# A change to a kernel

A Trainium2 kernel in raw Bass. Each change is traced through the code before it is run; then its result is given, and at the end why.

## The inputs

From the reference program:

~~~python
kernel_name = 'mk_recurrent_d1_jaxref_r4_699e76'
~~~

The reference program's inputs, by name, type and shape:

~~~text
L0_attn_x: float32 [4, 512, 512]
L0_attn_wq: float32 [2048, 512]
L0_attn_wk: float32 [512, 512]
L0_attn_wv: float32 [512, 512]
L0_attn_wo: float32 [512, 2048]
L0_ffn_gate_w: float32 [512, 1536]
L0_ffn_up_w: float32 [512, 1536]
L0_ffn_down_w: float32 [1536, 512]
L0_ffn_gate_scale: float32 [1536]
L0_ffn_up_scale: float32 [1536]
L0_ffn_down_scale: float32 [512]
~~~

## The kernel

This version passes the check below. Parts that the changes do not touch are left out, as marked.

~~~python
from contextlib import ExitStack
import concourse.bass as bass
from concourse import mybir
F32 = mybir.dt.float32
F32R = mybir.dt.float32r
I32 = mybir.dt.int32
ALU = mybir.AluOpType
ACT = mybir.ActivationFunctionType
P = 128
NB, S, D = 4, 512, 512
H, HKV, DH = 16, 4, 128
FF = 1536
EPS = 1e-5
KT = D // P
TT = S // P
MT = FF // P
NG = HKV
# ... lines 18 to 31 stand in the diff
PARTS = 3
NPARTS = MT * PARTS
WRING = 6
MRING = 3
MLEAD = MRING - 1
LN_AT = {(0, m): TT + m // 3 for m in (2, 5, 8, 10)} | {(1, m): 2 * TT + m for m in range(2 * TT)}
TRING = 3
QK = 1 + HG
# ... lines 40 to 46 stand in the diff
        def sb(name, shape, dt=F32, scope=ctx):
            return scope.enter_context(nc.sbuf_tensor(name, shape, dt))
# ... lines 49 to 54 stand in the diff
        x_sb = sb("x_sb", [P, 2, TT, D], scope=early)
        magic = sb("magic", [P, MRING, KT * P], scope=early)
        early_end = nc.sbuf_base
        early.close()
        aw = sb("aw", [P, 2, PT, KT, P], F32R)
        rope = sb("rope", [P, 2, S])
        assert nc.sbuf_base >= early_end
        mlp = ExitStack()
        xn123 = sb("xn123", [P, NB - 1, 2, KT, S], F32R, scope=mlp)
        gu_w = sb("gu_w", [P, MT, 3, KT, P], F32R, scope=mlp)
        fz = sb("fz", [P, 2, S], scope=mlp)
        fsplit = sb("fsplit", [P, FRING, 2, S], F32R, scope=mlp)
        gout = sb("gout", [P, KT, S], scope=mlp)
        scale_sb = sb("scale_sb", [P, 2 * MT + KT], scope=mlp)
        stats = sb("stats", [P, TT, 6], scope=mlp)
        mv = sb("mv", [P, TT, 2], scope=mlp)
        rs = sb("rs", [P, 6, TT], scope=mlp)
        rstd = sb("rstd", [P, NB, TT], scope=mlp)
        nmr = sb("nmr", [P, NB, TT], scope=mlp)
# ... lines 74 to 99 stand in the diff
            return xn123[:, tb - 1, part, k, :]
        x0_in = [sem(f"x0_in{i}") for i in range(TT)]; x_in = [sem("x_in0"), sem("x_in1")]; w_in = [sem(f"w_in{i}") for i in range(WRING)]; const_in = sem("const_in"); ident_sem = sem("ident_sem")
        stats_d = sem("stats_d"); var_d = sem("var_d"); pow_c = sem("pow_c"); pow_d = sem("pow_d"); newton = sem("newton")
        rstd_d = sem("rstd_d")
        normed = sem("normed"); ln_t = sem("ln_t"); ln_hi = sem("ln_hi"); ln_lo = sem("ln_lo")
        k_exp = sem("k_exp"); k_made = sem("k_made"); k_added = sem("k_added"); w_ready = sem("w_ready")
        gu_done = sem("gu_done"); silu_d = sem("silu_d"); f_d = sem("f_d"); f_hi = sem("f_hi"); f_lo = sem("f_lo")
# ... lines 107 to 118 stand in the diff
        def ln_ps(i):
            return down_ps[i] if i < TT else bank[7]
        def run_steps(eng, step):
            def group(g, final):
                step(g * NB, g, 0, start=True, final=final)
                with eng.Fori(1, NB - 1) as b:
                    step(b + g * NB, g, b, final=final)
                step(g * NB + (NB - 1), g, NB - 1, edge=not final, final=final, last=final)
            with eng.Fori(0, NG - 1) as g:
                group(g, False)
            group(NG - 1, True)
        @block.sync
        def _(sp):
            def load_x(tb):
                sp.dma_start(x_sb[:, tb % 2], x_nat[tb]).then_inc(x_in[tb % 2], 16)
            def load_w(q):
                if q >= WRING:
                    sp.wait_ge(w_ready, q - WRING + 1)
                sp.dma_start(stage[:, q % WRING, :], mlp_w[q // PARTS, :, q % PARTS, :]).then_inc(w_in[q % WRING], 16)
            def spill_xn(tb):
                sp.wait_ge(ln_lo, TT * (tb + 1))
                src = xn0[:] if tb == 0 else xn123[:, tb - 1]
                sp.dma_start(xn_dram[tb], src.bitcast(F32)).then_inc(xn_out, 16)
            def store_gates(tb):
                for d in range(KT):
                    sp.wait_ge(gate_d, tb * KT + d + 1)
                    sp.dma_start(g_dram[d, :, bass.ts(tb, S)], gout[:, d, :]).then_inc(gate_out, 16)
            for j in range(TT):
                sp.dma_start(x_sb[:, 0, j, :], x_nat[0, :, j, :]).then_inc(x0_in[j], 16)
            sp.dma_start(ident[:], ident_in).then_inc(ident_sem, 16)
# ... lines 149 to 154 stand in the diff
                if q == 8:
                    sp.wait_ge(ln_t, TT)
                    load_x(2)
                if q == 10:
                    spill_xn(0)
            spill_xn(1)
            load_x(3)
# ... lines 162 to 167 stand in the diff
            load_aw(0)
            sp.dma_start(rope[:], rope_tab).then_inc(rope_in, 16)
            store_gates(1)
# ... lines 171 to 181 stand in the diff
            def load_fin(b, u):
                sp.dma_start(fin_in[:, u % FINR, 0, :], x_t[u, :, bass.ts(b, S)]).then_inc(fin_ld[u % FINR], 16)
                sp.dma_start(fin_in[:, u % FINR, 1, :], g_dram[u, :, bass.ts(b, S)]).then_inc(fin_ld[u % FINR], 16)
            def group(g, final):
# ... lines 186 to 194 stand in the diff
                        sp.wait_ge(ow_lo, g * HG + HG)
                        sp.dma_start(stage[:], attn_w[g + 1]).then_inc(aw_in, 16)
                    if b == NB - 1 and not final:
                        sp.wait_ge(aw_lo, g * PT + 2 * PT)
                        sp.dma_start(stage[:, 0:HG, :], out_w[g + 1]).then_inc(ow_in, 16)
                    if not (final and b >= NB - 2):
                        load_xn(n + 1, (b + 2) % NB)
                    if final:
                        for u in range(KT):
                            sp.wait_ge(fin_d, b * KT + u + 1)
                            sp.dma_start(out[u, :, bass.ts(b, S)], fin[:, u % 2, :]).then_inc(stored[u % 2], 16)
                            if u + FINR < KT:
                                load_fin(b, u + FINR)
# ... lines 208 to 211 left out
            for parity in range(2):
                sp.wait_ge(stored[parity], 8 * KT * NB)
        @block.scalar
        def _(act):
# ... lines 216 to 220 left out
            def norm_hi(i):
# ... lines 222 to 224 left out
                act.copy(dst, ln_ps(i)[:].rearrange("p (k c) -> p k c", k=KT)).then_inc(ln_hi, 1)
            def silu_gate(tb, m):
                act.wait_ge(gu_done, tb * (2 * MT) + 2 * m + 1)
                if m >= 2 or not (isinstance(tb, int) and tb == 0):
                    act.wait_ge(f_lo, tb * MT + m - 1)
                act.activation(fz[:, m % 2, :], gu_ps[(2 * m) % 3][:], ACT.Silu,
                               scale=scale_sb[:, m:m + 1]).then_inc(silu_d, 1)
            def fuse_hi(tb, m):
                act.wait_ge(f_d, tb * MT + m + 1)
                if m >= FRING or not (isinstance(tb, int) and tb == 0):
                    act.wait_ge(down_d, tb * MT + m - FRING + 1)
                act.copy(fsplit[:, m % FRING, 0, :], fz[:, m % 2, :]).then_inc(f_hi, 1)
            def gates(tb):
                act.wait_ge(down_d, tb * MT + MT)
                if not (isinstance(tb, int) and tb == 0):
                    act.wait_ge(gate_out, tb * (16 * KT))
                for d in range(KT):
                    act.activation(gout[:, d, :], down_ps[d][:], ACT.Silu,
                                   scale=scale_sb[:, 2 * MT + d:2 * MT + d + 1]).then_inc(gate_d, 1)
# ... lines 244 to 259 left out
            def aw_split_hi(g, t):
                act.wait_ge(aw_in, g * 16 + 16)
                act.copy(aw[:, 0, t, :, :], stage[:, t, :]).then_inc(aw_hi, 1)
            def ow_split_hi(g, h):
                act.wait_ge(ow_in, g * 16 + 16)
                if h == 0:
                    if_later(act, g, lambda: act.wait_ge(out_d, g * (NB * KT)))
                act.copy(ow[:, 0, h, :], stage[:, h, :]).then_inc(ow_hi, 1)
            with act.Fori(2, NB) as tb:
                for m in range(MT):
                    silu_gate(tb, m)
                    fuse_hi(tb, m)
                    if m == FLAG - 1:
                        gates(tb - 1)
            for t in range(2):
                aw_split_hi(0, t)
# ... lines 276 to 281 stand in the diff
                act.wait_ge(qk_sum, n * QK + r + 1)
                if not first:
                    act.wait_ge(score_d, n * NBL)
                dst = k_r[:, 0, :] if r == 0 else q_r[:, 0, r - 1, :]
                act.copy(dst, rot1[:, r % RRING, :]).then_inc(qk_hi, 1)
            def turn(n, r):
                first = isinstance(n, int) and n == 0
# ... lines 289 to 291 left out
                if r >= RRING:
                    act.wait_ge(qk_sum, n * QK + r - RRING + 1)
                elif r == 0 and not first:
                    act.wait_ge(qk_sum, n * QK)
                act.copy(rot2[0:ROT, r % RRING, :], ps[ROT:, :])
                act.copy(rot2[ROT:, r % RRING, :], ps[0:ROT, :]).then_inc(turned, 1)
            def copy_vt(n):
                act.wait_ge(proj_d, n * PT + 2)
                if not (isinstance(n, int) and n == 0):
                    act.wait_ge(vt_d, n)
                act.copy(vt_sb[:], proj_ps[1][:]).then_inc(vt_copied, 1)
# ... lines 303 to 310 stand in the diff
                    for other in beside.get(r, ()):
                        other()
                    turn(n, r)
# ... lines 314 to 360 stand in the diff
            def mean_var(tb):
                if tb >= 1:
                    dve.wait_ge(x_in[tb % 2], 16 * ((tb + 1) // 2))
                if tb >= 1:
                    dve.wait_ge(rstd_d, tb)
# ... lines 366 to 374 left out
            def inv_std(tb):
                dve.wait_ge(pow_d, tb + 1)
                c = 9 * tb + 4
                dve.tensor_tensor(rs[:, 3, :], rs[:, 2, :], rs[:, 2, :], ALU.mult).then_inc(newton, 1)
                dve.wait_ge(newton, c + 1)
                dve.tensor_tensor(rs[:, 4, :], rs[:, 3, :], rs[:, 0, :], ALU.mult).then_inc(newton, 1)
                dve.wait_ge(newton, c + 2)
                dve.tensor_scalar(rs[:, 5, :], rs[:, 4, :], -0.5, 1.5, ALU.mult, ALU.add).then_inc(newton, 1)
                dve.wait_ge(newton, c + 3)
                dve.tensor_tensor(rstd[:, tb, :], rs[:, 5, :], rs[:, 2, :], ALU.mult).then_inc(newton, 1)
                dve.wait_ge(newton, c + 4)
                dve.tensor_tensor(rs[:, 3, :], mv[:, :, 0], rstd[:, tb, :], ALU.mult).then_inc(newton, 1)
                dve.wait_ge(newton, c + 5)
                dve.tensor_scalar(nmr[:, tb, :], rs[:, 3, :], -1.0, None, ALU.mult).then_inc(rstd_d, 1)
            def norm_lo(i):
# ... lines 390 to 394 left out
                dve.tensor_tensor(lo, ln_ps(i)[:].rearrange("p (k c) -> p k c", k=KT), hi.bitcast(F32),
                                  ALU.subtract).then_inc(ln_lo, 1)
            def w_magic(q):
# ... lines 398 to 403 left out
                dve.tensor_scalar(magic[:, q % MRING, :], magic[:, q % MRING, :], F8_SCALE, F8_FLOOR,
                                  ALU.mult, ALU.max).then_inc(k_made, 1)
            def w_round(q):
                dve.wait_ge(k_added, q + 1)
                dve.tensor_tensor(gu_w[:, q // PARTS, q % PARTS, :, :],
                                  stage[:, q % WRING, :].rearrange("p (k c) -> p k c", k=KT),
                                  magic[:, q % MRING, :].rearrange("p (k c) -> p k c", k=KT),
                                  ALU.subtract).then_inc(w_ready, 1)
            def fuse(tb, m):
                dve.wait_ge(gu_done, tb * (2 * MT) + 2 * m + 2)
                dve.wait_ge(silu_d, tb * MT + m + 1)
                dve.scalar_tensor_tensor(out=fz[:, m % 2, :], in0=gu_ps[(2 * m + 1) % 3][:],
                                         scalar=scale_sb[:, MT + m:MT + m + 1], in1=fz[:, m % 2, :],
                                         op0=ALU.mult, op1=ALU.mult).then_inc(f_d, 1)
# ... lines 418 to 445 left out
            def aw_split_lo(g, t):
                dve.wait_ge(aw_hi, g * PT + t + 1)
                dve.tensor_tensor(aw[:, 1, t, :, :],
                                  stage[:, t, :].rearrange("p (k c) -> p k c", k=KT),
                                  aw[:, 0, t, :, :].bitcast(F32), ALU.subtract).then_inc(aw_lo, 1)
            def ow_split_lo(g, h):
                dve.wait_ge(ow_hi, g * HG + h + 1)
                dve.tensor_tensor(ow[:, 1, h, :], stage[:, h, :], ow[:, 0, h, :].bitcast(F32),
                                  ALU.subtract).then_inc(ow_lo, 1)
            with dve.Fori(2, NB) as tb:
                for m in range(MT):
                    fuse(tb, m)
            for t in range(PT):
                aw_split_lo(0, t)
# ... lines 460 to 473 stand in the diff
            def qk_rest(n, r):
                dve.wait_ge(qk_hi, n * QK + r + 1)
                dst, hi = (k_r[:, 1, :], k_r[:, 0, :]) if r == 0 else (q_r[:, 1, r - 1, :], q_r[:, 0, r - 1, :])
                dve.tensor_tensor(dst, rot1[:, r % RRING, :], hi.bitcast(F32), ALU.subtract).then_inc(qk_lo, 1)
            def v_rest(n):
# ... lines 479 to 506 stand in the diff
            def finish(n, b, u):
                accumulate(n, b, u)
                dve.wait_ge(acc_d, n * KT + KT + u + 1)
                loads = len(range(u % FINR, KT, FINR))
                dve.wait_ge(fin_ld[u % FINR], b * (32 * loads) + (u // FINR + 1) * 32)
                dve.tensor_tensor(fin_in[:, u % FINR, 1, :], acc[:, b, u, :], fin_in[:, u % FINR, 1, :],
                                  ALU.mult).then_inc(fin_p, 1)
# ... lines 514 to 516 left out
                else:
                    if_later(dve, b, lambda: dve.wait_ge(stored[u % 2], b * (KT // 2) * 16))
                dve.tensor_tensor(fin[:, u % 2, :], fin_in[:, u % FINR, 1, :], fin_in[:, u % FINR, 0, :],
                                  ALU.add).then_inc(fin_d, 1)
            def step(n, g, b, start=False, edge=False, final=False, last=False):
                for t in range(HEAD, NBL):
# ... lines 523 to 547 stand in the diff
                        finish(n, b, u)
# ... lines 549 to 556 stand in the diff
            dve.sem_inc(acc_d, KT)
            run_steps(dve, step)
        @block.gpsimd
        def _(pool):
            pool.memset(rs[:, 1, :], -0.5).then_inc(pow_c, 1)
# ... lines 562 to 571 left out
            def fuse_rest(tb, m):
                pool.wait_ge(f_hi, tb * MT + m + 1)
                pool.tensor_tensor(fsplit[:, m % FRING, 1, :], fz[:, m % 2, :], fsplit[:, m % FRING, 0, :].bitcast(F32),
                                   ALU.subtract).then_inc(f_lo, 1)
# ... lines 576 to 578 left out
            for tb in range(2):
                for m in range(MT):
# ... lines 581 to 585 left out
                    if (tb, m) in ((0, 10), (1, 1)):
                        power(2 + tb)
                    fuse_rest(tb, m)
            with pool.Fori(2, NB) as tb:
                for m in range(MT):
# ... lines 591 to 616 stand in the diff
            def products(dst, pairs, start=True, stop=True):
                for x, (a, b) in enumerate(pairs):
                    last = pe.matmul(dst, a, b, start=start and x == 0, stop=stop and x == len(pairs) - 1)
                return last
            def ln_transpose(i):
# ... lines 622 to 624 left out
                for k in range(KT):
                    last = pe.transpose(ln_ps(i)[:, bass.ts(k, P)], x_sb[:, i // TT % 2, i % TT, bass.ts(k, P)], ident[:])
                last.then_inc(ln_t, 1)
            def gate_up(tb, m, s):
                q = 2 * m + s
                first = isinstance(tb, int) and tb == 0
                if not first or q >= 3:
                    was = q - 3
                    pe.wait_ge(f_d if was % 2 else silu_d, tb * MT + was // 2 + 1)
                products(gu_ps[q % 3][:], [(gu_w[:, m, s, k, :], xn_tb(tb, part, k))
                                           for part in range(2) for k in range(KT)]).then_inc(gu_done, 1)
            def down(tb, m):
                pe.wait_ge(f_lo, tb * MT + m + 1)
# ... lines 638 to 643 left out
                for d in range(KT):
                    last = products(down_ps[d][:], [(gu_w[:, m, 2, d, :], fsplit[:, m % FRING, part, :]) for part in range(2)],
                                    start=(m == 0), stop=(m == MT - 1))
                last.then_inc(down_d, 1)
# ... lines 648 to 666 left out
            with pe.Fori(2, NB) as tb:
                for m in range(MT):
# ... lines 669 to 672 left out
                    else:
                        down(tb - 1, m - FLAG + MT)
            SPLIT = [(0, 0), (0, 1), (1, 0)]
            def project(n, tile, g_edge=None):
                first = isinstance(n, int) and n == 0
                if g_edge is not None:
                    pe.wait_ge(aw_lo, g_edge * PT + tile + 1)
                if tile == 0 and not first:
                    pe.wait_ge(xn_in, n * 16)
# ... lines 682 to 688 stand in the diff
                                            for a, c in SPLIT for k in range(KT)]).then_inc(proj_d, 1)
# ... lines 690 to 725 stand in the diff
                elif u == 1:
                    if not last:
                        pe.wait_ge(rot_d, n * QK + QK + 2)
                elif u == 2:
                    if not last:
                        pe.wait_ge(rot_d, n * QK + 2 * QK)
                else:
                    pe.wait_ge(acc_d, n * KT + KT + 1)
                products(out_ps[u][:], [(ow[:, a, h, bass.ts(u, P)], o_r[:, c, h, :])
                                        for h in range(HG) for a, c in SPLIT]).then_inc(out_d, 1)
            def step(n, g, b, start=False, edge=False, final=False, last=False):
                g_edge = g + 1 if edge else None
                for t in range(HEAD, NBL + LAG):
                    if t < NBL:
                        scores(n, t)
                    if t == NBL and not last:
                        project(n + 1, 0, g_edge)
# ... lines 743 to 754 stand in the diff
            pe.wait_ge(f_d, NB * MT - 1)
            down(NB - 1, MT - 2)
            project(0, 0, 0)
            down(NB - 1, MT - 1)
            pe.wait_ge(silu_d, NB * MT)
            pe.wait_ge(f_d, NB * MT)
# ... lines 761 to 766 stand in the diff
def if_later(eng, n, wait):
    if not isinstance(n, int) or n > 0:
        wait()
def _constants():
    import numpy as np
    f = np.float32
    inv = f(1.0) / np.power(f(10000.0), np.arange(0, DH, 2, dtype=f) / f(DH)).astype(f)
    angle = (np.arange(S, dtype=f)[:, None] * inv[None, :]).astype(f).T.astype(np.float64)
    cos, sin = np.cos(angle), np.sin(angle)
# ... lines 776 to 785 stand in the diff
    import concourse.bacc as bacc
    from concourse.bass_utils import run_bass_kernel_spmd
    c = np.ascontiguousarray
    x = np.asarray(L0_attn_x)
    x_nat = c(x.reshape(NB, TT, P, D).transpose(0, 2, 1, 3))
    x_t = c(x.reshape(NB * S, KT, P).transpose(1, 2, 0))
    wq = np.asarray(L0_attn_wq).reshape(NG, HG, DH, KT, P)
    wk = np.asarray(L0_attn_wk).reshape(NG, 1, DH, KT, P)
    wv = np.asarray(L0_attn_wv).reshape(NG, 1, DH, KT, P)
    attn_w = c(np.concatenate([wk, wv, wq], axis=1).transpose(0, 4, 1, 3, 2).reshape(NG, P, PT, KT * P))
    out_w = c(np.asarray(L0_attn_wo).reshape(D, NG, HG, P).transpose(1, 3, 2, 0))
    gu = [np.asarray(w).reshape(KT, P, MT, P).transpose(2, 1, 0, 3) for w in (L0_ffn_gate_w, L0_ffn_up_w)]
    dw = np.asarray(L0_ffn_down_w).reshape(MT, P, KT, P)
# ... lines 799 to 807 stand in the diff
    attention_mlp_kernel(nc, *args, out)
    r = run_bass_kernel_spmd(nc, [{f"in_{k}": a for k, a in arrays.items()}], core_ids=[0])
    got = r.results[0]["out_t"]
    return got.reshape(D, NB, S).transpose(1, 2, 0)
~~~

## The check

Each version is built for the chip and then run in the instruction-level simulator with its race detector on. The run must end, and the outputs must be finite and agree with the reference within bounds. A version can fail by a data race, a semaphore race, a deadlock, NaN or inf, wrong values, a read of memory that it has not written, or a refusal by the build. The simulator fills memory that was never written with NaN and refuses most reads of bytes that still belong to an earlier tile. The race detector takes semaphore waits and drains, with what follows from them, as order. Queue order serves between TensorE's matmuls and transposes, except in the row-tile case below; on another engine it does not order a compute instruction's write after an earlier compute instruction's read, whatever the distance. It also counts as data races, when nothing orders them, two engines on one PSUM bank and 32-partition quadrant, reads included; two matmuls from different row tiles of one tiling mode into one bank and quadrant; and two Pool instructions in which different Q7 cores both read or both write the same 16 partitions, the cores being counted from each operand's start partition. A wait on an engine's compute instruction covers its earlier compute instructions. Most reads of SBUF or PSUM bytes last written under another tensor's name are refused, padding included.

## Change 1, to the kernel above

~~~diff
--- before.py
+++ after.py
@@ -18,14 +18,24 @@
 HG = H // HKV
 PT = 2 + HG
 ROT = DH // 2
-BLOCKS = [(i, j) for i in range(TT) for j in range(i + 1)]
+HALF = S // 2
+BLOCKS = [(3, 0, HG, 3, 1), (2, 0, 2, 2, 2), (2, 2, 2, 2, 2), (0, 0, HG, 1, 1), (1, 0, HG, 1, 1), (0, 0, HG, 0, 1)]
 NBL = len(BLOCKS)
-LAST = [max(t for t, (i, _) in enumerate(BLOCKS) if i == q) for q in range(TT)]
+OTILES = [(slice(0, 2), slice(HALF, S)), (slice(2, 4), slice(HALF, S)),
+          (slice(0, HG), slice(P, 2 * P)), (slice(0, HG), slice(0, P))]
+ODONE = [1, 2, 4, 5]
+OF_BLOCK = [None, 0, 1, 2, 2, 3]
+NOT = len(OTILES)
 LAG = 3
-SRING = 4
+VD = HALF // P
+QD = HG // 2
+SC = VD + QD
+NEL = SC + NBL
+NDEC = VD + NBL
+SRING = 5
 HEAD = 3
 RRING = 3
-AW_AT = (3, 5, 7, 9)
+AW_AT = (3, 4, 5)
 FINR = 3
 FLAG = 2
 FRING = FLAG + 1
@@ -40,7 +50,7 @@
 EXP_MASK = 0x7F800000
 F8_SCALE = 1.5 * 2.0**20
 F8_FLOOR = 1.5 * 2.0**14
-def attention_mlp_kernel(nc, x_nat, x_t, attn_w, out_w, mlp_w, scales, rope_tab, decay_tab, ident_in, out):
+def attention_mlp_kernel(nc, x_nat, x_t, attn_w, out_w, mlp_w, scales, rope_tab, decay_tab, q_decay_tab, k_decay_tab, ident_in, out):
     ctx = ExitStack()
     with ctx:
         sem = lambda name: ctx.enter_context(nc.semaphore(name))
@@ -49,6 +59,7 @@
         xn_dram = nc.dram_tensor("xn_split", (NB, P, 2, KT, S), F32, kind="Internal").ap()
         g_dram = nc.dram_tensor("mlp_gate", (KT, P, NB * S), F32, kind="Internal").ap()
         ident = sb("ident", [P, P])
+        k_decay = sb("k_decay", [P, NG, VD, HG])
         xn0 = sb("xn0", [P, 2, KT, S], F32R)
         stage = sb("stage", [P, WRING, KT * P])
         early = ExitStack()
@@ -74,26 +85,30 @@
         mlp.close()
         q_r = sb("q_r", [P, 2, HG, S], F32R)
         k_r = sb("k_r", [P, 2, S], F32R)
+        kn_r = sb("kn_r", [P, 2, VD, DH], F32R)
         v_r = sb("v_r", [P, 2, TT, DH], F32R)
         ow = sb("ow", [P, 2, HG, D], F32R)
-        s_sb = sb("s_sb", [P, TRING, HG, P])
         vt_sb = sb("vt_sb", [P, S])
+        d_sb = sb("d_sb", [P, SRING, S])
+        d_r = sb("d_r", [P, SRING, 2, S], F32R)
+        o_r = sb("o_r", [P, 2, HG, S], F32R)
         acc = sb("acc", [P, NB, KT, S])
-        o_r = sb("o_r", [P, 2, HG, S], F32R)
-        s_r = sb("s_r", [P, SRING, 2, HG, P], F32R)
-        decay = sb("decay", [P, TT, HG, P])
         rot1 = sb("rot1", [P, RRING, S])
         rot2 = sb("rot2", [P, RRING, S])
-        fin_in = sb("fin_in", [P, FINR, 2, S])
+        st_r = sb("st_r", [P, 2, HG, DH], F32R)
+        decay = sb("decay", [P, HG, 2, P])
+        q_decay = sb("q_decay", [P, HG, HALF])
         fin = sb("fin", [P, 2, S])
+        fin_in = stage[:].rearrange("p (r t) s -> p r t s", t=2)
         bank = [ctx.enter_context(nc.psum_tensor(f"bank{i}", [P, 512], F32)) for i in range(8)]
         down_ps = bank[0:4]
         gu_ps = bank[4:7]
         sc_ps = bank[0:3]
-        o_ps = [bank[3], bank[6]]
+        o_ps = [bank[3], bank[6], bank[7], bank[3]]
+        inter_ps = o_ps[0:2]
         proj_ps = [bank[4], bank[5], bank[0], bank[1], bank[2], bank[4]]
         out_ps = [bank[5], bank[0], bank[4], bank[5]]
-        vt_ps = bank[7]
+        vt_ps, kt_ps, st_ps = bank[6], bank[7], bank[3]
         def xn_tb(tb, part, k):
             if isinstance(tb, int) and tb == 0:
                 return xn0[:, part, k, :]
@@ -107,12 +122,14 @@
         down_d = sem("down_d"); gate_d = sem("gate_d"); gate_out = sem("gate_out"); xn_out = sem("xn_out")
         aw_in = sem("aw_in"); aw_hi = sem("aw_hi"); aw_lo = sem("aw_lo")
         ow_in = sem("ow_in"); ow_hi = sem("ow_hi"); ow_lo = sem("ow_lo")
-        rope_in = sem("rope_in"); decay_in = sem("decay_in"); xn_in = sem("xn_in")
+        rope_in = sem("rope_in"); decay_in = sem("decay_in"); k_decay_in = sem("k_decay_in"); xn_in = sem("xn_in")
         zeroed = sem("zeroed")
         proj_d = sem("proj_d"); turned = sem("turned"); rot_d = sem("rot_d"); qk_sum = sem("qk_sum"); qk_hi = sem("qk_hi"); qk_lo = sem("qk_lo")
         vt_copied = sem("vt_copied"); vt_d = sem("vt_d"); v_hi = sem("v_hi"); v_lo = sem("v_lo")
-        score_d = sem("score_d"); decayed = sem("decayed"); s_hi = sem("s_hi"); s_lo = sem("s_lo")
-        pv_d = sem("pv_d"); o_hi = sem("o_hi"); o_lo = sem("o_lo")
+        kt_d = sem("kt_d"); kn_hi = sem("kn_hi"); kn_lo = sem("kn_lo")
+        st_hi = sem("st_hi"); st_lo = sem("st_lo");
+        score_d = sem("score_d"); decayed = sem("decayed"); q_decayed = sem("q_decayed"); d_hi = sem("d_hi"); d_lo = sem("d_lo")
+        d_used = sem("d_used"); o_hi = sem("o_hi"); o_lo = sem("o_lo")
         out_d = sem("out_d"); acc_d = sem("acc_d")
         fin_ld = [sem(f"fin_ld{i}") for i in range(FINR)]; fin_p = sem("fin_p"); fin_d = sem("fin_d"); stored = [sem("stored0"), sem("stored1")]
         block = ctx.enter_context(nc.Block())
@@ -149,6 +166,7 @@
             for q in range(3):
                 load_w(q)
             sp.dma_start(scale_sb[:], scales).then_inc(const_in, 16)
+            sp.dma_start(k_decay[:], k_decay_tab).then_inc(k_decay_in, 16)
             load_x(1)
             for q in range(3, NPARTS):
                 load_w(q)
@@ -162,6 +180,9 @@
             spill_xn(2)
             store_gates(0)
             spill_xn(3)
+            def load_decay(g):
+                sp.dma_start(decay[:], decay_tab[g]).then_inc(decay_in, 16)
+                sp.dma_start(q_decay[:], q_decay_tab[g]).then_inc(decay_in, 16)
             def load_aw(g):
                 sp.dma_start(stage[:], attn_w[g]).then_inc(aw_in, 16)
             sp.wait_ge(w_ready, NPARTS)
@@ -171,11 +192,11 @@
             with sp.Fori(2, NB) as tb:
                 store_gates(tb)
             sp.wait_ge(down_d, NB * MT)
-            sp.dma_start(decay[:], decay_tab[0]).then_inc(decay_in, 16)
+            sp.wait_ge(gate_out, 16 * KT * NB)
+            load_decay(0)
             sp.wait_ge(aw_lo, PT)
             sp.dma_start(stage[:, 0:HG, :], out_w[0]).then_inc(ow_in, 16)
             sp.wait_ge(xn_out, 16 * NB)
-            sp.wait_ge(gate_out, 16 * KT * NB)
             def load_xn(n, b):
                 sp.wait_ge(proj_d, n * PT + PT)
                 sp.dma_start(xn0[:].bitcast(F32), xn_dram[b]).then_inc(xn_in, 16)
@@ -186,9 +207,11 @@
                 for b in range(NB):
                     n = g * NB + b
                     if b == NB - 1 and not final:
-                        sp.wait_ge(decayed, n * NBL + NBL)
-                        sp.dma_start(decay[:], decay_tab[g + 1]).then_inc(decay_in, 16)
+                        sp.wait_ge(decayed, n * NDEC + NDEC)
+                        load_decay(g + 1)
                     if final:
+                        if b == 0:
+                            sp.wait_ge(ow_lo, g * HG + HG)
                         for u in range(FINR):
                             load_fin(b, u)
                     if b == 0 and not final:
@@ -276,6 +299,7 @@
             gates(NB - 1)
             for t in range(2, PT):
                 aw_split_hi(0, t)
+            act.wait_ge(down_d, NB * MT)
             act.wait_ge(xn_out, 16 * NB)
             def qk_round(n, r):
                 first = isinstance(n, int) and n == 0
@@ -303,8 +327,26 @@
             def v_round(n):
                 act.wait_ge(vt_d, n + 1)
                 if not (isinstance(n, int) and n == 0):
-                    act.wait_ge(pv_d, n * NBL)
+                    act.wait_ge(d_used, n * NEL)
                 act.copy(v_r[:, 0, :, :], vt_ps[:].rearrange("p (t e) -> p t e", t=TT)).then_inc(v_hi, 1)
+            def kn_round(n):
+                act.wait_ge(kt_d, n + 1)
+                act.copy(kn_r[:, 0, :, :], kt_ps[:, 0:HALF].rearrange("p (t e) -> p t e", t=VD)).then_inc(kn_hi, 1)
+            def st_round(n):
+                act.wait_ge(d_used, n * NEL + VD)
+                if isinstance(n, int) and n == 0:
+                    act.wait_ge(gate_out, 16 * KT * NB)
+                act.copy(st_r[:, 0, :, :], st_ps[:].rearrange("p (h e) -> p h e", h=HG)).then_inc(st_hi, 1)
+            def decayed_round(n, e):
+                if VD <= e < SC:
+                    act.wait_ge(q_decayed, n * HG + 2 * (e - VD) + 2)
+                else:
+                    act.wait_ge(decayed, n * NDEC + (e if e < VD else e - QD) + 1)
+                if e >= SRING:
+                    act.wait_ge(d_used, n * NEL + e - SRING + 1)
+                else:
+                    if_later(act, n, lambda: act.wait_ge(d_used, n * NEL + (e - SRING + 1)))
+                act.copy(d_r[:, e % SRING, 0, :], d_sb[:, e % SRING, :]).then_inc(d_hi, 1)
             def projections(n, beside={}):
                 copy_vt(n)
                 for r in range(1, QK):
@@ -314,47 +356,45 @@
                     qk_round(n, r - 1)
                     if r == 2:
                         v_round(n)
+                        kn_round(n)
+                    if r == 3:
+                        for e in range(VD):
+                            decayed_round(n, e)
+                decayed_round(n, VD)
                 qk_round(n, QK - 1)
+                decayed_round(n, VD + 1)
+                st_round(n)
             def o_round(n, i):
-                act.wait_ge(pv_d, n * NBL + LAST[i] + 1)
+                act.wait_ge(d_used, n * NEL + SC + ODONE[i] + 1)
                 if not (isinstance(n, int) and n == 0) and i == 0:
                     act.wait_ge(out_d, n * KT)
-                act.copy(o_r[:, 0, :, bass.ts(i, P)],
-                         o_ps[i % 2][:].rearrange("p (h c) -> p h c", h=HG)).then_inc(o_hi, 1)
-            def score_round(n, t):
-                act.wait_ge(decayed, n * NBL + t + 1)
-                if t >= SRING:
-                    act.wait_ge(pv_d, n * NBL + t - SRING + 1)
-                elif t == 0:
-                    if_later(act, n, lambda: act.wait_ge(pv_d, n * NBL))
-                act.copy(s_r[:, t % SRING, 0, :, :], s_sb[:, t % TRING, :, :]).then_inc(s_hi, 1)
+                hs, qs = OTILES[i]
+                act.copy(o_r[:, 0, hs, qs], o_ps[i][:].rearrange("p (h c) -> p h c", h=hs.stop - hs.start)).then_inc(o_hi, 1)
             def step(n, g, b, start=False, edge=False, final=False, last=False):
                 for t in range(HEAD, NBL):
-                    score_round(n, t)
+                    decayed_round(n, SC + t)
                     if edge and t in AW_AT:
                         aw_split_hi(g + 1, AW_AT.index(t))
-                    for i in range(TT):
-                        if t == LAST[i] + LAG + 1:
-                            o_round(n, i)
+                for i in range(2):
+                    o_round(n, i)
                 if not last:
                     turn(n + 1, 0)
-                for i in range(TT):
-                    if LAST[i] + LAG + 1 >= NBL:
-                        o_round(n, i)
+                for i in range(2, NOT):
+                    o_round(n, i)
                 if last:
                     return
                 beside = {}
                 if edge:
-                    beside = {r: [lambda t=t: aw_split_hi(g + 1, t)] for r, t in ((1, 4), (2, 5))}
+                    beside = {r: [lambda t=t: aw_split_hi(g + 1, t)] for r, t in ((1, 3), (2, 4), (3, 5))}
                 if start:
                     beside = {r: [lambda h=r - 1: ow_split_hi(g, h)] for r in range(1, QK)}
                 projections(n + 1, beside)
                 for t in range(HEAD):
-                    score_round(n + 1, t)
+                    decayed_round(n + 1, SC + t)
             turn(0, 0)
             projections(0)
             for t in range(HEAD):
-                score_round(0, t)
+                decayed_round(0, SC + t)
             run_steps(act, step)
         @block.vector
         def _(dve):
@@ -460,14 +500,20 @@
             dve.wait_ge(down_d, NB * MT)
             dve.wait_ge(xn_out, 16 * NB)
             dve.wait_ge(rope_in, 16)
+            dve.wait_ge(k_decay_in, 16)
             def rotate(n, r):
                 first = isinstance(n, int) and n == 0
                 tile = 0 if r == 0 else r + 1
                 dve.wait_ge(turned, n * QK + r + 1)
                 if r >= RRING:
                     dve.wait_ge(qk_lo, n * QK + r - RRING + 1)
+                    if r == RRING:
+                        dve.wait_ge(kt_d, n + 1)
+                    else:
+                        dve.wait_ge(q_decayed, n * HG + r - RRING)
                 elif r == 0 and not first:
                     dve.wait_ge(qk_lo, n * QK)
+                    dve.wait_ge(q_decayed, n * HG)
                 dve.tensor_tensor(rot1[:, r % RRING, :], proj_ps[tile][:], rope[:, 0, :], ALU.mult)
                 dve.tensor_tensor(rot2[:, r % RRING, :], rot2[:, r % RRING, :], rope[:, 1, :],
                                   ALU.mult).then_inc(rot_d, 1)
@@ -479,28 +525,60 @@
                 dve.wait_ge(v_hi, n + 1)
                 dve.tensor_tensor(v_r[:, 1, :, :], vt_ps[:].rearrange("p (t e) -> p t e", t=TT),
                                   v_r[:, 0, :, :].bitcast(F32), ALU.subtract).then_inc(v_lo, 1)
-            def projections(n, beside={}):
+            def v_decay(n, g, j):
+                if_later(dve, n, lambda: dve.wait_ge(d_lo, n * NEL + (j - SRING + 1)))
+                dve.tensor_tensor(d_sb[:, j, :].rearrange("p (h e) -> p h e", h=HG),
+                                  vt_ps[:, bass.ts(j, P)].unsqueeze(1).broadcast_to([P, HG, DH]),
+                                  k_decay[:, g, j, :].unsqueeze(2).broadcast_to([P, HG, DH]), ALU.mult).then_inc(decayed, 1)
+            def q_decay_head(n, h):
+                e = VD + h // 2
+                if h % 2 == 0:
+                    if_later(dve, n, lambda: dve.wait_ge(d_lo, n * NEL + (e - SRING + 1)))
+                dve.tensor_tensor(d_sb[:, e, bass.ts(h % 2, HALF)], rot1[:, (h + 1) % RRING, HALF:S],
+                                  q_decay[:, h, :], ALU.mult).then_inc(q_decayed, 1)
+            def kn_rest(n):
+                dve.wait_ge(kn_hi, n + 1)
+                dve.tensor_tensor(kn_r[:, 1, :, :], kt_ps[:, 0:HALF].rearrange("p (t e) -> p t e", t=VD),
+                                  kn_r[:, 0, :, :].bitcast(F32), ALU.subtract).then_inc(kn_lo, 1)
+            def st_rest(n):
+                dve.wait_ge(st_hi, n + 1)
+                dve.tensor_tensor(st_r[:, 1, :, :], st_ps[:].rearrange("p (h e) -> p h e", h=HG),
+                                  st_r[:, 0, :, :].bitcast(F32), ALU.subtract).then_inc(st_lo, 1)
+            def projections(n, g, tables=None, beside={}):
                 for r in range(1, QK):
+                    if r == 2:
+                        if tables is not None:
+                            dve.wait_ge(decay_in, tables * 32 + 32)
                     for other in beside.get(r, ()):
                         other()
                     rotate(n, r)
                     qk_rest(n, r - 1)
                     if r == 2:
                         v_rest(n)
+                        for j in range(VD):
+                            v_decay(n, g, j)
+                        kn_rest(n)
+                    if r >= 2:
+                        q_decay_head(n, r - 2)
                 qk_rest(n, QK - 1)
+                q_decay_head(n, HG - 1)
+                st_rest(n)
             def decay_block(n, t):
-                i, j = BLOCKS[t]
+                j, h0, nh, i0, ni = BLOCKS[t]
+                e = SC + t
                 dve.wait_ge(score_d, n * NBL + t + 1)
-                if t >= TRING:
-                    dve.wait_ge(s_lo, n * NBL + t - TRING + 1)
-                elif t == 0:
-                    if_later(dve, n, lambda: dve.wait_ge(s_lo, n * NBL))
-                dve.tensor_tensor(s_sb[:, t % TRING, :, :], sc_ps[t % TRING][:].rearrange("p (h c) -> p h c", h=HG),
-                                  decay[:, i - j, :, :], ALU.mult).then_inc(decayed, 1)
+                if e >= SRING:
+                    dve.wait_ge(d_lo, n * NEL + e - SRING + 1)
+                else:
+                    if_later(dve, n, lambda: dve.wait_ge(d_lo, n * NEL + (e - SRING + 1)))
+                by_head = lambda ap: ap.rearrange("p (h i c) -> p h i c", h=nh, i=ni)
+                dve.tensor_tensor(by_head(d_sb[:, e % SRING, :]), by_head(sc_ps[t % TRING][:]),
+                                  decay[:, h0:h0 + nh, i0 - j:i0 - j + ni, :], ALU.mult).then_inc(decayed, 1)
             def o_rest(n, i):
-                dve.wait_ge(o_hi, n * TT + i + 1)
-                dve.tensor_tensor(o_r[:, 1, :, bass.ts(i, P)], o_ps[i % 2][:].rearrange("p (h c) -> p h c", h=HG),
-                                  o_r[:, 0, :, bass.ts(i, P)].bitcast(F32), ALU.subtract).then_inc(o_lo, 1)
+                dve.wait_ge(o_hi, n * NOT + i + 1)
+                hs, qs = OTILES[i]
+                dve.tensor_tensor(o_r[:, 1, hs, qs], o_ps[i][:].rearrange("p (h c) -> p h c", h=hs.stop - hs.start),
+                                  o_r[:, 0, hs, qs].bitcast(F32), ALU.subtract).then_inc(o_lo, 1)
             def accumulate(n, b, u):
                 dve.wait_ge(out_d, n * KT + u + 1)
                 dve.tensor_tensor(acc[:, b, u, :], out_ps[u][:], acc[:, b, u, :], ALU.add).then_inc(acc_d, 1)
@@ -523,25 +601,21 @@
                     decay_block(n, t)
                     if edge and t in AW_AT:
                         aw_split_lo(g + 1, AW_AT.index(t))
-                    for i in range(TT):
-                        if t == LAST[i] + LAG + 1:
-                            o_rest(n, i)
+                for i in range(2):
+                    o_rest(n, i)
                 if not last:
                     rotate(n + 1, 0)
-                for i in range(TT):
-                    if LAST[i] + LAG + 1 >= NBL:
-                        o_rest(n, i)
+                for i in range(2, NOT):
+                    o_rest(n, i)
                 if not last:
                     beside = {}
                     if edge:
-                        beside = {r: [lambda t=t: aw_split_lo(g + 1, t)] for r, t in ((1, 4), (2, 5))}
+                        beside = {r: [lambda t=t: aw_split_lo(g + 1, t)] for r, t in ((1, 3), (2, 4), (3, 5))}
                     if start:
                         beside = {r: [lambda h=r - 1: ow_split_lo(g, h)] for r in range(1, QK)}
-                    projections(n + 1, beside)
+                    projections(n + 1, g + 1 if edge else g, g + 1 if edge else None, beside)
                 for u in range(KT):
                     if u == KT - 1 and not last:
-                        if edge:
-                            dve.wait_ge(decay_in, g * 16 + 32)
                         for t in range(HEAD):
                             decay_block(n + 1, t)
                     if final:
@@ -549,8 +623,7 @@
                     else:
                         accumulate(n, b, u)
             rotate(0, 0)
-            projections(0)
-            dve.wait_ge(decay_in, 16)
+            projections(0, 0, 0)
             for t in range(HEAD):
                 decay_block(0, t)
             dve.wait_ge(zeroed, 1)
@@ -591,26 +664,31 @@
                     fuse_rest(tb, m)
             pool.wait_ge(down_d, NB * MT)
             pool.memset(acc[:], 0.0).then_inc(zeroed, 1)
+            def decayed_rest(n, e):
+                pool.wait_ge(d_hi, n * NEL + e + 1)
+                pool.tensor_tensor(d_r[:, e % SRING, 1, :], d_sb[:, e % SRING, :],
+                                   d_r[:, e % SRING, 0, :].bitcast(F32), ALU.subtract).then_inc(d_lo, 1)
             def projections(n):
                 for r in range(QK):
                     pool.wait_ge(rot_d, n * QK + r + 1)
                     pool.tensor_tensor(rot1[:, r % RRING, :], rot1[:, r % RRING, :], rot2[:, r % RRING, :],
                                        ALU.add).then_inc(qk_sum, 1)
-            def score_rest(n, t):
-                pool.wait_ge(s_hi, n * NBL + t + 1)
-                pool.tensor_tensor(s_r[:, t % SRING, 1, :, :], s_sb[:, t % TRING, :, :],
-                                   s_r[:, t % SRING, 0, :, :].bitcast(F32), ALU.subtract).then_inc(s_lo, 1)
+                    if r == 3:
+                        for e in range(VD):
+                            decayed_rest(n, e)
+                for e in range(VD, SC):
+                    decayed_rest(n, e)
             def step(n, g, b, start=False, edge=False, final=False, last=False):
                 for t in range(HEAD, NBL):
-                    score_rest(n, t)
+                    decayed_rest(n, SC + t)
                 if last:
                     return
                 projections(n + 1)
                 for t in range(HEAD):
-                    score_rest(n + 1, t)
+                    decayed_rest(n + 1, SC + t)
             projections(0)
             for t in range(HEAD):
-                score_rest(0, t)
+                decayed_rest(0, SC + t)
             run_steps(pool, step)
         @block.tensor
         def _(pe):
@@ -682,7 +760,7 @@
                 if tile < 2 and not first:
                     pe.wait_ge(acc_d, (n - 1) * KT + 3 + tile)
                 elif 2 <= tile < PT - 1 and not first:
-                    pe.wait_ge(decayed, n * NBL)
+                    pe.wait_ge(decayed, n * NDEC)
                 elif tile == PT - 1:
                     pe.wait_ge(rot_d, n * QK + 1)
                 products(proj_ps[tile][:], [(aw[:, a, tile, k, :], xn0[:, c, k, :])
@@ -690,36 +768,67 @@
             def transpose_v(n):
                 pe.wait_ge(vt_copied, n + 1)
                 if not (isinstance(n, int) and n == 0):
-                    pe.wait_ge(v_lo, n)
+                    pe.wait_ge(o_lo, (n - 1) * NOT + 2)
                 for j in range(TT):
                     last = pe.transpose(vt_ps[:, bass.ts(j, P)], vt_sb[:, bass.ts(j, P)], ident[:])
                 last.then_inc(vt_d, 1)
-            def projections(n, g_edge=None, skip_first=False):
+            def transpose_k(n):
+                pe.wait_ge(qk_sum, n * QK + 1)
+                if not (isinstance(n, int) and n == 0):
+                    pe.wait_ge(o_lo, (n - 1) * NOT + 3)
+                for j in range(VD):
+                    last = pe.transpose(kt_ps[:, bass.ts(j, P)], rot1[:, 0, bass.ts(j, P)], ident[:])
+                last.then_inc(kt_d, 1)
+            def state(n):
+                pe.wait_ge(kn_lo, n + 1)
+                if_later(pe, n, lambda: pe.wait_ge(o_lo, n * NOT))
+                for j in range(VD):
+                    pe.wait_ge(d_lo, n * NEL + j + 1)
+                    products(st_ps[:], [(kn_r[:, a, j, :], d_r[:, j, c, :]) for a, c in SPLIT],
+                                    start=(j == 0), stop=(j == VD - 1)).then_inc(d_used, 1)
+            def inter(n):
+                pe.wait_ge(st_lo, n + 1)
+                pe.wait_ge(decayed, n * NDEC + VD)
+                for x in range(QD):
+                    pe.wait_ge(d_lo, n * NEL + VD + x + 1)
+                    tile = inter_ps[x][:].rearrange("p (h c) -> p h c", h=2)
+                    for h in range(2):
+                        last = products(tile[:, h, :], [(st_r[:, a, 2 * x + h, :], d_r[:, VD + x, c, bass.ts(h, HALF)])
+                                                        for a, c in SPLIT], start=(h == 0), stop=False)
+                    last.then_inc(d_used, 1)
+            def projections(n, g_edge=None, skip_first=1):
                 for tile in range(skip_first, PT):
                     project(n, tile, g_edge)
                     if tile == 3:
                         transpose_v(n)
+                        transpose_k(n)
+                state(n)
             def scores(n, t):
-                i, j = BLOCKS[t]
+                j, h0, nh, i0, ni = BLOCKS[t]
                 if t >= TRING:
-                    pe.wait_ge(decayed, n * NBL + t - TRING + 1)
+                    pe.wait_ge(decayed, n * NDEC + VD + t - TRING + 1)
                 elif t == 0:
                     pe.wait_ge(qk_lo, n * QK + QK)
                     if_later(pe, n, lambda: pe.wait_ge(acc_d, n * KT + 2))
-                products(sc_ps[t % TRING][:], [(k_r[:, a, bass.ts(j, P)], q_r[:, c, :, bass.ts(i, P)])
+                products(sc_ps[t % TRING][:], [(k_r[:, a, bass.ts(j, P)], q_r[:, c, h0:h0 + nh, i0 * P:(i0 + ni) * P])
                                                for a, c in SPLIT]).then_inc(score_d, 1)
             def times_v(n, t):
-                i, j = BLOCKS[t]
+                j, h0, nh, i0, ni = BLOCKS[t]
+                e = SC + t
+                pairs = lambda cols: [(v_r[:, a, j, :], d_r[:, e % SRING, c, cols]) for a, c in SPLIT]
                 if t == 0:
                     pe.wait_ge(v_lo, n + 1)
-                if j == 0:
-                    if i >= 2:
-                        pe.wait_ge(o_lo, n * TT + i - 1)
-                    elif i == 0:
-                        if_later(pe, n, lambda: pe.wait_ge(o_lo, n * TT))
-                pe.wait_ge(s_lo, n * NBL + t + 1)
-                products(o_ps[i % 2][:], [(v_r[:, a, j, :], s_r[:, t % SRING, c, :, :]) for a, c in SPLIT],
-                         start=(j == 0), stop=(j == i)).then_inc(pv_d, 1)
+                if t == NBL - 1:
+                    pe.wait_ge(o_lo, n * NOT + 1)
+                pe.wait_ge(d_lo, n * NEL + e + 1)
+                if t == 0:
+                    for x in range(2):
+                        tile = o_ps[x][:].rearrange("p (h c) -> p h c", h=2)[:, :, P:HALF]
+                        last = products(tile, pairs(slice(x * HALF, (x + 1) * HALF)), start=False, stop=False)
+                    last.then_inc(d_used, 1)
+                else:
+                    x = OF_BLOCK[t]
+                    products(o_ps[x][:], pairs(slice(0, S)), start=t in (3, 5), stop=t in ODONE).then_inc(d_used, 1)
             def out_projection(n, g, u, last):
                 if u == 0:
                     pe.wait_ge(acc_d, n * KT + KT) if last else pe.wait_ge(vt_copied, n + 2)
@@ -743,12 +852,13 @@
                     if t >= LAG:
                         times_v(n, t - LAG)
                 if not last:
-                    projections(n + 1, g_edge, skip_first=True)
-                pe.wait_ge(o_lo, n * TT + TT)
+                    projections(n + 1, g_edge)
+                pe.wait_ge(o_lo, n * NOT + NOT)
                 if start:
                     pe.wait_ge(ow_lo, g * HG + HG)
                 for u in range(KT):
                     if u == KT - 1 and not last:
+                        inter(n + 1)
                         for t in range(HEAD):
                             scores(n + 1, t)
                     out_projection(n, g, u, last)
@@ -761,6 +871,7 @@
             project(0, 1, 0)
             pe.wait_ge(gate_d, NB * KT)
             projections(0, 0, skip_first=2)
+            inter(0)
             for t in range(HEAD):
                 scores(0, t)
             run_steps(pe, step)
@@ -776,10 +887,14 @@
     rope = np.stack([np.concatenate([cos, cos]), np.concatenate([-sin, sin])], axis=1).astype(f)
     lam = np.exp2(-8.0 * np.arange(1, H + 1, dtype=np.float64) / H)
     j = np.arange(P)[:, None, None]
-    dist = P * np.arange(TT)[None, :, None] + np.arange(P)[None, None, :] - j
+    dist = P * np.arange(2)[None, :, None] + np.arange(P)[None, None, :] - j
     table = np.where(dist >= 0, np.exp(-lam[:, None, None, None] * np.maximum(dist, 0)), 0.0)
-    decay = table.reshape(NG, HG, P, TT, P).transpose(0, 2, 3, 1, 4).astype(f)
-    return rope, np.ascontiguousarray(decay), np.eye(P, dtype=f)
+    decay = table.reshape(NG, HG, P, 2, P).transpose(0, 2, 1, 3, 4).astype(f)
+    q_decay = np.exp(-lam[:, None] * np.arange(1, HALF + 1)).reshape(NG, 1, HG, HALF)
+    q_decay = np.broadcast_to(q_decay, (NG, P, HG, HALF)).astype(f)
+    k_decay = np.exp(-lam[:, None] * np.arange(HALF - 1, -1, -1)).reshape(NG, HG, VD, P).transpose(3, 0, 2, 1).astype(f)
+    c = np.ascontiguousarray
+    return rope, c(decay), c(q_decay), c(k_decay), np.eye(P, dtype=f)
 def kernel(L0_attn_x, L0_attn_wq, L0_attn_wk, L0_attn_wv, L0_attn_wo, L0_ffn_gate_w, L0_ffn_up_w, L0_ffn_down_w,
            L0_ffn_gate_scale, L0_ffn_up_scale, L0_ffn_down_scale):
     import numpy as np
@@ -799,9 +914,9 @@
     mlp_w = c(np.stack(gu + [dw], axis=2).reshape(MT, P, PARTS, KT * P))
     scales = c(np.concatenate([np.asarray(L0_ffn_gate_scale).reshape(MT, P), np.asarray(L0_ffn_up_scale).reshape(MT, P),
                                np.asarray(L0_ffn_down_scale).reshape(KT, P)]).T)
-    rope, decay, ident = _constants()
+    rope, decay, q_decay, k_decay, ident = _constants()
     arrays = {"x_nat": x_nat, "x_t": x_t, "attn_w": attn_w, "out_w": out_w, "mlp_w": mlp_w, "scales": scales,
-              "rope": rope, "decay": decay, "ident": ident}
+              "rope": rope, "decay": decay, "q_decay": q_decay, "k_decay": k_decay, "ident": ident}
     nc = bacc.Bacc("TRN2", target_bir_lowering=False, num_devices=1)
     args = [nc.dram_tensor(f"in_{k}", a.shape, F32, kind="ExternalInput").ap() for k, a in arrays.items()]
     out = nc.dram_tensor("out_t", (KT, P, NB * S), F32, kind="ExternalOutput").ap()
~~~

### Trace

1. The diff, in order.
   - Constants: `BLOCKS` becomes 6 tuples, `SC`=4, `NEL`=10, `NDEC`=8, `SRING`=5, `AW_AT`=(3,4,5).
   - Signature and `k_decay`: two new tables, one new SBUF tensor.
   - Buffers: `kn_r`, `d_sb`, `d_r`, `st_r` and `q_decay` are new, `s_sb` and `s_r` are gone, `decay` shrinks, and `fin_in` becomes a view of `stage`.
   - PSUM: `o_ps` is banks 3,6,7,3; `vt_ps` 6, `kt_ps` 7, `st_ps` 3.
   - Semaphores: `d_hi`/`d_lo`/`d_used`, `q_decayed`, `kt_d`, `kn_*`, `st_*`, `k_decay_in`.
   - SP: `load_decay`, with the `gate_out` wait moved ahead, and an `ow_lo` wait before `load_fin`.
   - ACT, DVE, Pool and PE: a state path is added for keys 0-255 against queries 256-511.
   - Host: the tables are rebuilt.

2. SBUF, bytes per partition. Base: ident 512, k_decay 128, xn0 16384, stage 12288, aw 24576, rope 4096 = 57984. After `mlp.close()`: q_r 16384, k_r 4096, kn_r 2048, v_r 4096, ow 16384, vt_sb 2048, d_sb 10240, d_r 20480, o_r 16384, acc 32768, rot1 6144, rot2 6144, st_r 4096, decay 4096, q_decay 4096, fin 4096 = 153600. The total is 211584. The Trainium skill's SBUF page gives about 208 KiB usable, so about 1,200 bytes remain. The mlp phase totals about 205,900. It fits, narrowly.

3. Which mlp bytes do the new buffers cover? Offsets: xn123 0-49152, gu_w to 122880, fz to 126976, fsplit to 139264, gout to 147456, then scale_sb and the statistics.
   - rot2 (131072-137216) lies on fsplit, which PE reads. ACT writes rot2 after the new `act.wait_ge(down_d, NB * MT)`.
   - st_r (137216-141312) touches fsplit and gout. `st_round(0)` waits `gate_out` 16*KT*NB.
   - decay and q_decay lie on gout, scale_sb and the statistics. SP waits `gate_out` before `load_decay(0)`, and the stores follow every `gates` activation.
   - d_sb and rot1 are written by DVE after `down_d` and `xn_out`.

4. Ring counts. Elements e=0,1 are v, 2,3 are q, 4..9 are blocks; since 10 is a multiple of 5, the slot is e%5 in every n. At n=1, `v_decay` j=0 waits `d_lo` 10+0-4=6, which is e=5 of n=0, slot 0. Block e=4 waits 10, and e=9 waits 10+5, the rest of e=4. ACT uses the same numbers on `d_used`. PE increments `d_used` 2 (state) + 2 (inter) + 6 (times_v) = 10, in element order. `decayed` rises 2+6=8, and block e=4 waits for count e-QD+1=3, which is right. `q_decayed` waits for 2 and 4, both halves of a slot.

5. rot1 has new readers. `transpose_k` reads slot 0; `rotate` r=3 reuses it after `kt_d` n+1. `q_decay_head(0)` reads slot 1; r=4 waits `q_decayed` n*4+1. The next r=0 waits `q_decayed` n*4, which covers slots 0, 1 and 2. Is the Pool add visible to `q_decay_head`? Head h follows `qk_rest(n, h+1)`, whose `qk_hi` follows `qk_sum`. Yes.

6. PSUM.
   - Bank 6: `transpose_v` waits `o_lo` (n-1)*4+2, tile 1 drained. `inter` writes bank 6 after `decayed` n*8+2, which covers `v_rest` and `v_decay`; `v_round` comes before through `v_hi`.
   - Bank 7: `transpose_k` waits `o_lo` (n-1)*4+3. times_v(3) comes after `state`, which waited `kn_lo`.
   - Bank 3: `state` waits `o_lo` n*4, `inter` waits `st_lo`, times_v(5) waits `o_lo` n*4+1, the drain of tile 0.
   - Banks 0-2: scores t>=3 wait `decayed` n*8+2+t-2, the block that held the bank.

   Every handover is ordered.

7. Written bits in `inter`: head 0 has start=True, clearing the whole bank; head 1 has start=False and finds clear bits in its 256 columns, so it overwrites and then adds. The Trainium skill's PSUM page allows this for disjoint columns. times_v(0) adds into columns 128-255 of each head with bits set, and t=1,2 add into the full tile. Tiles 2 and 3 start at t=3 and t=5. No partial sum is lost.

8. Could the engines block each other?
   - In projections(n), PE does tiles 1-3, `transpose_v`, `transpose_k` (needs `qk_sum` n*5+1, from the earlier rotate 0), tiles 4 and 5, then `state`.
   - ACT at r=2 does v_round and kn_round; at r=3 decayed_round 0 and 1. DVE produced those at r=2.
   - Pool does sum r=3, then rest 0 and 1, then sum r=4. ACT's qk_round(3) needs only sum 4.
   - e=2 needs head 1 (r=3). qk_round(4) comes before e=3, and head 3 waits through qk_rest(4). Closed.
   - st_round then waits `d_used` n*10+2 from `state`; st_rest lets `inter` run, placed after projections on PE.
   - In step: ACT e=9 waits `d_used` n*10+5, times_v(0), issued beside scores(3). times_v(5) waits o_rest(0), ahead of rotate on DVE. project(n+1,0) at t=6 supplies the turn that precedes o_round(2).

9. Edge group: aw tiles 0,1,2 split at t=3,4,5, tiles 3,4,5 at r=1,2,3. rotate(3) needs projected tile 4, split at r=2. SP reloads both tables after `decayed` n*8+8, later than all q_decay reads on DVE. DVE waits (g+1)*32+32 at r=2, before head 0 and the blocks. Both transfers must be full for that count. No cycle.

10. Overwrites of kn_r, st_r and v_r: `kn_round(n)` waits `kt_d`, later on PE than state(n-1). `st_round` waits a `d_used` later than inter(n-1). `v_round` waits `d_used` n*10. All covered.

11. fin_in on stage: the view is the same tensor, so the name holds. In the final group, b=0 waits `ow_lo` g*HG+HG before loading over out_w. The splits run in projections(13), whose input is already requested, so SP's wait ends. Later batches load after all four `fin_d`.

12. Values: state decay gives exp(-lam*(255-k)) and q gives exp(-lam*(q-255)); the product is exp(-lam*(q-k)). Blocks cover j=3/i=3, j=2/i=2,3, j=0/i=1, j=1/i=1, j=0/i=0: exactly the remaining causal pairs. decay index i-j is 0 or 1. k_decay transposes to [P,NG,VD,HG], decay to [NG,P,HG,2,P]. The host dictionary order matches the signature. Underflow goes to zero, no infinity. lhsT is tokens by dk for the state and dk by e for inter, both right.

13. Operands: each new DVE read has at most one PSUM input; Pool touches SBUF only. `k_decay[:, g, j, :]` has a register index as `acc[:, b, u, :]` has. k_decay is loaded once, and DVE waits `k_decay_in` 16.

14. No fault was found. The riskiest new access is the bank 3 reuse by times_v(5) over tile 0, closed by `pe.wait_ge(o_lo, n * NOT + 1)`. What remains uncertain is the narrow SBUF margin and the builder's acceptance of the broadcast and strided operands. The forecast is a pass.

Verdict before the run: it passes the check (chance of passing: 83 in 100).

### Result

The version passed the check.

## Why change 1 passed

A near version failed with a data race:

~~~text
RaceCondition: Single-core race (core 0)
WRITE(rot2) without proper synchronization with prior op WRITE(gout) which is Activation instruction #143, but this WRITE is only synchronized with Activation instructions through #141.
Prior Instruction I-713 : ACT Activation wait:S[gate_out]>=192 out=[dt.float32@gout_set:[[2048, 128], [1, 512]]] in=[dt.float32@bank0_set:[[512, 128], [1, 512]], 0, dt.float32@scale_sb_set+24:[[28, 128], [1, 1]], 0] func=ActivationFunctionType.Silu  update:S[gate_d]++1
Current Instruction I-728 : ACT TensorCopy wait:S[proj_d]>=1 out=[dt.float32@rot2_set:[[1536, 64], [1, 512]]] in=[dt.float32@bank4_set+32768:[[512, 64], [1, 512]]] 
~~~

From that version to this one:

~~~diff
--- before.py
+++ after.py
@@ -88,5 +88,4 @@
         kn_r = sb("kn_r", [P, 2, VD, DH], F32R)
         v_r = sb("v_r", [P, 2, TT, DH], F32R)
-        st_r = sb("st_r", [P, 2, HG, DH], F32R)
         ow = sb("ow", [P, 2, HG, D], F32R)
         vt_sb = sb("vt_sb", [P, S])
@@ -95,7 +94,8 @@
         o_r = sb("o_r", [P, 2, HG, S], F32R)
         acc = sb("acc", [P, NB, KT, S])
-        decay = sb("decay", [P, HG, 2, P])
         rot1 = sb("rot1", [P, RRING, S])
         rot2 = sb("rot2", [P, RRING, S])
+        st_r = sb("st_r", [P, 2, HG, DH], F32R)
+        decay = sb("decay", [P, HG, 2, P])
         q_decay = sb("q_decay", [P, HG, HALF])
         fin = sb("fin", [P, 2, S])
@@ -335,4 +335,6 @@
             def st_round(n):
                 act.wait_ge(d_used, n * NEL + VD)
+                if isinstance(n, int) and n == 0:
+                    act.wait_ge(gate_out, 16 * KT * NB)
                 act.copy(st_r[:, 0, :, :], st_ps[:].rearrange("p (h e) -> p h e", h=HG)).then_inc(st_hi, 1)
             def decayed_round(n, e):
~~~

The place most easily broken is the MLP memory that the attention buffers reuse. Offsets are bytes per partition from the start of `xn123`: `fsplit` is 126976-139264 and `gout` 139264-147456. In the passing order `rot2` is 131072-137216, all inside `fsplit`. `act.wait_ge(down_d, NB * MT)` puts its first write after the last `down` matmul.

The near version had `st_r` and `decay`, 4096 bytes each, ahead of `rot2`. That moved `rot2` to 139264-145408, onto `gout`. Its first `turn` adds only `proj_d>=1` to ACT's earlier waits on `down_d` and `xn_out`, and none of them waits for the last `gates`. The message says the write is ordered after ACT only through #141, while the `gout` write it names, I-713, is #143. The rule comes from the check: only waits and drains, with what follows from them, give order there, and ACT queue order does not serve.

The passing version puts `st_r` at 137216-141312, so its first 2048 bytes lie on `fsplit` and its last 2048 on `gout`. `act.wait_ge(gate_out, 16 * KT * NB)` in `st_round` waits for 256, every gate store. Each store follows its `gate_d` wait, so both the ACT writes and the DMA reads of `gout` are over. `decay` and `q_decay` cover the rest of `gout`, and SP waits for the same count before `load_decay(0)`. The new order without the `st_round` wait was not run.

The trace in hindsight. The forecast was right. Step 3 decided it: it places `rot2` at 131072-137216 on `fsplit` and `st_r` across `fsplit` and `gout`, and names the `down_d` and `gate_out` waits that close them. Step 14 ranks the bank 3 reuse as the riskiest access, while the near run failed over `rot2` and `gout`; the bank 3 line is sound by the code. The result settles both open doubts of step 14 for this build: the 211584 bytes fit, and the broadcast and strided operands were accepted. It settles nothing about the chip. No step rested on a guess about left-out lines.

To carry over. When buffers are added or reordered in memory that an earlier phase used, recompute each new buffer's byte range. For every old tensor it covers, find the wait on the writing engine that orders its first write after that tensor's last write and last read, since this race detector does not take ACT queue order for it.
